# Two cross-attention layers with a quantised gated FFN and an expert FFN

A Trainium2 kernel in raw Bass, and a series of changes to it. Each change is traced through the code, then its result is given.

Each layer walks four batches of 512 tokens and runs 16-head cross-attention against 77 context positions, with heads taken in groups of three and a last group of one. Queries and keys are split into high and low parts, and DMAs stack these on partitions in `qst` and `kst`, together with a mask row and rows for the score maxima, so that one matmul yields masked, shifted scores. PE runs the matmuls and transposes into PSUM banks, ACT does the exponentials and copies, DVE does the splits, masks and reductions, and Pool and SP issue DMAs and small work. Job lists built by `order` fix each engine's program, and explicit semaphores with running counts order every hand-over. Between and beside the attention passes come a feed-forward block rounded to integers and a gated set of expert blocks.

## The inputs

The reference program's inputs, by name, type and shape:

~~~text
x: float32 [4, 512, 128]
ctx_768: float32 [4, 77, 96]
mask_BxS2_bf1: bool [4, 77]
L0_xattn_Wq: float32 [128, 128]
L0_xattn_bq: float32 [128]
L0_xattn_Wkv: float32 [256, 96]
L0_xattn_bkv: float32 [256]
L0_xattn_Wo: float32 [128, 128]
L0_xattn_bo: float32 [128]
L0_ffn_clip_x: float32 [1]
L0_ffn_clip_down: float32 [1]
L0_ffn_w_gate: float32 [352, 128]
L0_ffn_w_up: float32 [352, 128]
L0_ffn_w_down: float32 [128, 352]
L1_xattn_Wq: float32 [128, 128]
L1_xattn_Wk: float32 [96, 128]
L1_xattn_Wv: float32 [96, 128]
L1_xattn_Wo: float32 [128, 128]
L1_ffn_gate_w: float32 [8, 128]
L1_ffn_gate_b: float32 [8]
L1_ffn_rms_w: float32 [8]
L1_ffn_w1: float32 [8, 128, 256]
L1_ffn_b1: float32 [8, 256]
L1_ffn_w2: float32 [8, 256, 128]
L1_ffn_b2: float32 [8, 128]
~~~

## The kernel

This version passes the check below. Parts that the changes do not touch are left out, as marked.

~~~python
from contextlib import ExitStack
import numpy as np
import concourse.bass as bass
from concourse import mybir
F32 = mybir.dt.float32
F32R = mybir.dt.float32r
BF16 = mybir.dt.bfloat16
U8 = mybir.dt.uint8
ALU = mybir.AluOpType
ACT = mybir.ActivationFunctionType
AX = mybir.AxisListType
B, S, D = 4, 512, 128
NT = S // 128
M, MP = 77, 78
C = 96
H, HD = 16, 8
G, HG = 6, 3
HEADS = [3, 3, 3, 3, 3, 1]
COLS = [h * MP for h in HEADS]
KC = H * MP
PR = 117
KEYS = [(g, c) for c in range(2) for g in range(4)] + [(4, 0), (5, 0), (4, 1)]
NK = len(KEYS)
NA = 8
PAIRS = [(0, 1), (2, 3), (4, 5)]
NTOK = len(PAIRS) * NT
QR = HG * HD
MASKROW, MAXROW, KROWS = 3 * QR, 3 * QR + 1, 3 * QR + 1 + 2 * HG
VC = 32 * G
ROW0 = [QR * g for g in range(G - 1)] + [H * HD - QR]
STACK = [MAXROW + 2 * n for n in HEADS]
CP = 112
I0 = 352
IT = [128, 128, 96]
E, HE = 8, 256
NH = E * HE // 128
NE = NH * B
SCALE = float(HD) ** -0.5
NEG = -(2.0 ** 127)
MAGIC = 1.5 * 2.0 ** 23
QMAX = 127.0
HF = HR = 4
LN_EPS = 1e-5
EPS32 = float(np.finfo(np.float32).eps)
CW = 128 + HG + 1 + 2
AT = (
# ... lines 47 to 61 left out
BESIDE = dict(
# ... lines 63 to 73 left out
FFN = dict(
# ... lines 75 to 87 left out
    w2load=[-20.0],
)
LATE = (
    dict(ACT=dict(key=0.01, pva=0.467, pvb=0.467), DVE=dict(on=0.145), POOL={}, SP={}, PE={}),
    dict(ACT=dict(key=0.01, pva=0.467, pvb=0.467), DVE=dict(on=0.145, w1=1.5), POOL=dict(w1=0.7), SP={}, PE={}),
)
def order(L, engine):
    late = LATE[L][engine]
    jobs = [(16 * b + t + late.get(job, 0), job, b, part) for b in range(B) for job, times in AT[L].items() for part, t in enumerate(times)]
    jobs += [(t + late.get(job, 0), job, part, 0) for job, times in (FFN if L else BESIDE).items() for part, t in enumerate(times)]
    jobs.sort(key=lambda entry: entry[0])
    return [entry[1:] for entry in jobs]
def misc_banks():
# ... lines 101 to 116 left out
def act_banks():
    jobs = []
    for L in range(2):
        for job, b, j in order(L, "PE"):
            if job == "key":
                jobs.append(("key", B * L + b, j))
            elif job == "w1":
                jobs.append(("w1", 0, b))
    return {job: n % 2 for n, job in enumerate(jobs)}
def build(nc, a, out):
    with ExitStack() as ctx:
        def sb(name, shape, dt=F32):
            return ctx.enter_context(nc.sbuf_tensor(name, shape, dt))
        def earlier(name, shape, dt=F32):
            with nc.sbuf_tensor(name, shape, dt) as t:
                return t
        def ps(name):
            return ctx.enter_context(nc.psum_tensor(name, [128, 512], F32))
        def sem(name):
            return ctx.enter_context(nc.semaphore(name))
# ... lines 137 to 153 left out
        wk = ctxw[0:C + 1, B * MP:B * MP + 2 * D].rearrange("p (n d) -> p n d", n=2)
        wv = ctxw[0:C + 1, B * MP + 2 * D:].rearrange("p (n d) -> p n d", n=2)
        wqo = sb("wqo", [D, 4, D])
        wq, wo = wqo[:, 0:2, :], wqo[:, 2:4, :]
        bo = sb("bo_sb", [128, D])
        cmask = sb("cmask", [128, B, MP], U8)
        kst = sb("kst", [128, B, KC], F32R)
        vbd = sb("vbd", [PR, 2, B, 2, VC])
        qhi = sb("qhi", [128, 2, S], F32R)
        qlo = sb("qlo", [128, 2, S], F32R)
        qst = sb("qst", [128, 2, G, S], F32R)
        mx = sb("mx", [128, 2, NT, H, 2])
        mthi = sb("mthi", [2 * H, S], F32R)
        mthl = sb("mthl", [2 * H, 2, S], F32R)
        p = sb("p", [PR, NK, S])
        hbuf = earlier("hbuf", [128, 12 * S])
        h0 = hbuf[:, :].rearrange("p (b n c) -> p b n c", b=B, n=3)
# ... lines 171 to 214 left out
        NKB = 2 * B * HG * MP
        with nc.sbuf_tensor("karea", [128, NKB + 2 * B * MP], F32R) as karea, \
                nc.sbuf_tensor("kfarea", [128, B * MP + B * HG * MP], F32) as kfarea:
# ... lines 218 to 244 left out
        gate_bank, up_bank = tok + [pv, ysum], fun + misc
        down_bank = (pv, ysum)
        m_of, f_of = misc_banks(), act_banks()
        x_in = [sem(f"x_in{b}") for b in range(B)]
        s_names = (
            "consts_in bo_in ctx_in wkv_in vmask_in wq_in wqo_in krow_in qrow_in mask_in wffn_in clip_in w1_in w2_in gate_in "
            "const_set extra_ready ctxr_ready kt_put k_read k_first k_split vr_put v_set xb_set "
            "var_ready eps_self rstd_ready xn_ready xt_put xt_copied q_put q_hi q_lo "
            "tok_put tok_maxed mt_put mx_doubled mt_hi mt_split key_put p_ready pva_put pvb_put ova_copied ovb_copied on_put o_normed ot_put ot_copied "
            "att_put x_attended dve_self pool_self "
            "wq_rounded wqT_put wqT_copied sd_diag sd_put csc_ready "
            "part_max row_put row_max bc_put nt_put nt_copied ax_ready h_cleared gus_ready xq_ready xq_pool rq_ready xqt_copied g_put u_put silu_ready h_ready "
            "hq_f hq_ready d_put x_ffn w1_split w2_split b2_summed xt1_put x1_hi x1_lo lg_put lg_ms lg_r lg_d lg_e ng_ready "
            "w1_put gelu_ready h_hi h_lo w2_done yt_copied yT_put y_done out_done"
        )
        q = {n: sem(n) for n in s_names.split()}
        stack_q = [[sem(f"stack_q{i}_{g}") for g in range(G)] for i in range(2)]
        stack_m = [[sem(f"stack_m{i}_{g}") for g in range(G)] for i in range(2)]
        kst_in = [[sem(f"kst_in{i}_{g}") for g in range(G)] for i in range(3)]
        block = ctx.enter_context(nc.Block())
        def key_stack(queue, g, b0, b1_, landed):
            cols = slice(sum(COLS[:g]), sum(COLS[:g + 1]))
            for r, half in enumerate((0, 1, 0)):
                queue.dma_start(kst[QR * r:QR * r + QR, b0:b1_, cols].bitcast(F32),
                                kbd[ROW0[g]:ROW0[g] + QR, half, b0:b1_, 0:HEADS[g], :].rearrange("p b h j -> p b (h j)").bitcast(F32)
                                ).then_inc(landed[g], 16)
        @block.sync
        def _(sp):
            def x_load(b):
                sp.dma_start(x[:, NT * b:NT * b + NT, :], a["x"][b].rearrange("(p t) d -> p t d", t=NT)).then_inc(x_in[b], 16)
            x_load(0)
            sp.dma_start(wqo[:, 0, :], a["wqo"][:, 0, :]).then_inc(q["wq_in"], 16)
            x_load(1)
            sp.dma_start(wqo[:, 1:4, :], a["wqo"][:, 1:4, :]).then_inc(q["wqo_in"], 16)
            x_load(2)
            x_load(3)
            sp.wait_ge(q["k_first"], 1)
            for g in range(0, G, 2):
                key_stack(sp, g, 0, 1, kst_in[0])
            def late_loads():
                sp.dma_start(cmask[:, :, 0:M], a["mask"].partition_broadcast(128)).then_inc(q["mask_in"], 16)
                for w, src in ((wg0, a["w_gate"]), (wu0, a["w_up"])):
                    sp.dma_start(w[:, 0:2, :], src[0:256, :].rearrange("(t p) d -> p t d", p=128)).then_inc(q["wffn_in"], 16)
                    sp.dma_start(w[0:IT[2], 2, :], src[256:I0, :]).then_inc(q["wffn_in"], 16)
                sp.dma_start(wd0[:, :], a["w_down"]).then_inc(q["wffn_in"], 16)
                sp.dma_start(bo[:, :], a["bo"].partition_broadcast(128)).then_inc(q["bo_in"], 16)
                sp.dma_start(clip[:, :], a["clip"].partition_broadcast(128)).then_inc(q["clip_in"], 16)
            def move(dst, src, done):
                sp.dma_start(dst.bitcast(F32), src.bitcast(F32)).then_inc(done, 16)
            for L in range(2):
                if L == 1:
                    sp.wait_ge(q["k_split"], 2)
                    sp.wait_ge(q["key_put"], NK * B)
                    for g in range(G):
                        key_stack(sp, g, 0, B, kst_in[1])
                for job, b, _ in order(L, "SP"):
                    u = B * L + b
                    if job == "q":
                        sp.wait_ge(q["q_hi"], u + 1)
                        if u >= 2:
                            sp.wait_ge(q["key_put"], NK * (u - 1))
                        for g in range(G):
                            r = slice(ROW0[g], ROW0[g] + QR)
                            move(qst[0:QR, u % 2, g, :], qhi[r, u % 2, :], stack_q[u % 2][g])
                            if u > 0:
                                move(qst[QR:2 * QR, u % 2, g, :], qhi[r, u % 2, :], stack_q[u % 2][g])
                            if g == 0:
                                sp.wait_ge(q["q_lo"], u + 1)
                            move(qst[2 * QR:3 * QR, u % 2, g, :], qlo[r, u % 2, :], stack_q[u % 2][g])
                        if u == 0:
                            late_loads()
                    if job == "y":
                        sp.wait_ge(q["y_done"], b + 1)
                        sp.dma_start(out[b].rearrange("(p t) d -> p t d", t=NT), xn[:, NT * b:NT * b + NT, :]).then_inc(q["out_done"], 16)
            sp.wait_ge(q["out_done"], 16 * B)
        @block.gpsimd
        def _(pool):
            sent = {}
            def done(ins, name):
                sent[name] = sent.get(name, 0) + 1
                ins.then_inc(q[name], 1)
                pool.wait_ge(q[name], sent[name])
            def rstd_of(n):
                b = n % B
                pool.wait_ge(q["var_ready"], n + 1)
                done(nc.gpsimd.tensor_scalar(veps[:, b, :], mv[:, b, :, 1], LN_EPS, None, ALU.add), "eps_self")
                done(nc.gpsimd.tensor_tensor(rstd[:, b, :], veps[:, b, :], mhalf[:, 0:NT], ALU.pow), "rstd_ready")
            def max_rows(u):
                pool.wait_ge(q["mt_split"], u + 1)
                for g in range(G):
                    n = 2 * HEADS[g]
                    pool.dma_start(qst[MAXROW:MAXROW + n, u % 2, g, :].bitcast(F32), mthl[2 * HG * g:2 * HG * g + n, u % 2, :].bitcast(F32)
                                   ).then_inc(stack_m[u % 2][g], 16)
            def bias_added(b):
                pool.wait_ge(q["bo_in"], 16)
                pool.wait_ge(q["xn_ready"], b + 1)
                for t in range(NT):
                    done(nc.gpsimd.tensor_tensor(x[:, NT * b + t, :], x[:, NT * b + t, :], bo[:, :], ALU.add), "xb_set")
            def gate_loads():
                pool.dma_start(gwf[:, :], a["gate_wT"]).then_inc(q["gate_in"], 16)
                pool.dma_start(gb[:, :], a["gate_b"].partition_broadcast(128)).then_inc(q["gate_in"], 16)
                pool.dma_start(rw[:, :], a["rms_w"].partition_broadcast(128)).then_inc(q["gate_in"], 16)
                pool.dma_start(b1[:, :], a["b1"]).then_inc(q["gate_in"], 16)
                pool.dma_start(b2[:, :], a["b2"]).then_inc(q["gate_in"], 16)
            done(nc.gpsimd.memset(mhalf[:, :], -0.5), "pool_self")
            pool.dma_start(kst[MASKROW:KROWS, :, :].rearrange("p b k -> p (b k)"), a["krows"].bitcast(F32R)).then_inc(q["krow_in"], 16)
            pool.dma_start(qst[MASKROW:MASKROW + 1, :, :, :].rearrange("p s g c -> p (s g) c"), a["ones"].bitcast(F32R)).then_inc(q["qrow_in"], 16)
            for ap, value in ((ebase[:, :], float(np.e)), (magic[:, :], -MAGIC), (ones[:, :], 1.0), (axb[:, :, :], 0.0)):
                done(nc.gpsimd.memset(ap, value), "const_set")
            for job, b, _ in order(0, "POOL"):
                if job == "lnstat":
                    rstd_of(b)
                if job == "kstack" and b == 0:
                    pool.wait_ge(q["k_first"], 1)
                    for g in range(1, G, 2):
                        key_stack(pool, g, 0, 1, kst_in[0])
                if job == "kstack" and b == 1:
                    pool.wait_ge(q["k_split"], 1)
                    for g in range(G):
                        key_stack(pool, g, 1, B, kst_in[2])
                if job == "lnx0":
# ... lines 366 to 372 left out
                if job == "vr" and b == B - 1:
                    pool.dma_start(w1raw[:, :].rearrange("d (e h) -> d e h", e=E), a["w1"].rearrange("e d h -> d e h")).then_inc(q["w1_in"], 16)
            pool.wait_ge(q["extra_ready"], 1)
            pool.wait_ge(q["key_put"], NK * B)
            pool.wait_ge(q["krow_in"], 16)
            for g in range(G):
                n = HEADS[g]
                pool.dma_start(kst[MASKROW:MASKROW + 1, :, sum(COLS[:g]):sum(COLS[:g + 1])],
                               kextra.rearrange("p (b h j) -> p b h j", b=B, h=HG)[:, :, 0:n, :].rearrange("p b h j -> p b (h j)").bitcast(F32R)
                               ).then_inc(q["krow_in"], 16)
            pool.wait_ge(q["vr_put"], 2 * B)
            pool.wait_ge(q["v_set"], 2 * B)
            done(nc.gpsimd.memset(h0[96:128, :, 2, :], 0.0), "h_cleared")
            pool.wait_ge(q["rq_ready"], 1)
# ... lines 387 to 394 left out
            for g in range(G):
                pool.wait_ge(kst_in[1][g], 48)
            pool.wait_ge(q["krow_in"], 16 * (G + 1))
            pool.dma_start(w2raw[:, :].rearrange("p (n d) -> p n d", n=NH),
                           a["w2"].rearrange("e (s p) d -> p (e s) d", p=128)).then_inc(q["w2_in"], 16)
            for job, b, _ in order(1, "POOL"):
# ... lines 401 to 410 left out
                if job == "w1":
                    pool.wait_ge(q["gelu_ready"], b + 1)
                    if b >= HR:
                        pool.wait_ge(q["w2_done"], b - HR + 1)
                    nc.gpsimd.tensor_copy(hh[:, b % HR, :], hf[:, b % HF, :]).then_inc(q["h_hi"], 1)
                if job == "ga":
                    pool.wait_ge(q["lg_ms"], b + 1)
# ... lines 418 to 423 left out
        def _(act):
# ... lines 425 to 430 left out
            act.activation(ctxr, ctxt.rearrange("p (b j) -> p b j", b=B).unsqueeze(2).broadcast_to([C + 1, B, HG, MP]), ACT.Copy
                           ).then_inc(q["ctxr_ready"], 1)
            def weights_transposed(j):
                if j == 0:
# ... lines 435 to 442 left out
                if j < 2:
                    act.activation((wgT, wuT)[j][:, :], src[:, 0:I0], ACT.Identity, bias=magic[:, 0:1]).then_inc(q["wqT_copied"], 1)
                else:
                    act.activation(wdT[:, 0:2, :], src[:, 0:256].rearrange("p (t d) -> p t d", t=2), ACT.Identity, bias=magic[:, 0:1])
                    act.activation(wdT[0:IT[2], 2, :], src[0:IT[2], 256:384], ACT.Identity, bias=magic[0:IT[2], 0:1]).then_inc(q["wqT_copied"], 1)
            def attention(L):
                for job, b, j in order(L, "ACT"):
                    u = B * L + b
                    if job == "key":
                        g, c = KEYS[j]
                        w = min(PR, COLS[g])
                        act.wait_ge(q["key_put"], NK * u + j + 1)
                        if u >= 1:
                            act.wait_ge(q["pva_put"] if j < NA else q["pvb_put"], u)
                        act.activation(p[0:w, j, :], fun[f_of["key", u, j]][0:w, :], ACT.Exp, scale=SCALE).then_inc(q["p_ready"], 1)
                    if job == "xt":
                        act.wait_ge(q["xt_put"], u + 1)
                        if u >= 2:
                            act.wait_ge(q["q_put"], u - 1)
                        act.activation(xt[:, u % 2, :], misc[m_of["xt", L, b]][:, :], ACT.Copy).then_inc(q["xt_copied"], 1)
                    if job == "pva":
                        act.wait_ge(q["pva_put"], u + 1)
# ... lines 465 to 467 left out
                    if job == "pvb":
                        act.wait_ge(q["pvb_put"], u + 1)
                        if u >= 1:
                            act.wait_ge(q["on_put"], u)
                        act.activation(ovb, misc[m_of["pvb", L, b]][0:64, :], ACT.Copy).then_inc(q["ovb_copied"], 1)
                    if job == "q":
                        act.wait_ge(q["q_put"], u + 1)
                        if u >= 2:
                            for g in range(G):
                                act.wait_ge(stack_q[u % 2][g], 48 * (u // 2))
                        if u == 0:
                            act.wait_ge(q["consts_in"], 16)
                        act.activation(qhi[:, u % 2, :], misc[m_of["q", L, b]][:, :], ACT.Identity, bias=bq[:, L:L + 1]).then_inc(q["q_hi"], 1)
                        if u == 0:
                            act.wait_ge(q["q_hi"], 1)
                            for g in range(G):
                                r = slice(ROW0[g], ROW0[g] + QR)
                                act.dma_start(qst[QR:2 * QR, 0, g, :].bitcast(F32), qhi[r, 0, :].bitcast(F32)).then_inc(stack_q[0][g], 16)
                    if job == "ot":
                        act.wait_ge(q["ot_put"], u + 1)
                        if u >= 1:
                            act.wait_ge(q["att_put"], u)
                        act.activation(ot, misc[m_of["ot", L, b]][:, :], ACT.Copy).then_inc(q["ot_copied"], 1)
                    if job == "max":
                        act.wait_ge(q["mt_put"], u + 1)
                        if u >= 1:
                            act.wait_ge(q["mt_split"], u)
                        act.activation(mthi[:, :], misc[m_of["max", L, b]][0:2 * H, :], ACT.Copy).then_inc(q["mt_hi"], 1)
                    if job == "wqt":
                        weights_transposed(b)
# ... lines 498 to 502 left out
                    if job == "hround":
                        act.wait_ge(q["hq_f"], b + 1)
                        act.activation(hq[:, b, :, :], h0[:, b, :, :], ACT.Identity, bias=magic[:, 0:1]).then_inc(q["hq_ready"], 1)
                    if job == "x1":
                        act.wait_ge(q["xt1_put"], b + 1)
                        if b < 2:
                            act.wait_ge(q["x_ffn"], B)
                        else:
                            act.wait_ge(q["w1_put"], NH * (b - 1))
                            act.wait_ge(q["lg_put"], b - 1)
                        act.activation(xh1[:, b % 2, :], misc[m_of["x1", 0, b]][:, :], ACT.Copy).then_inc(q["x1_hi"], 1)
                    if job == "w1":
                        act.wait_ge(q["w1_put"], b + 1)
# ... lines 516 to 518 left out
                        if b >= HF:
                            act.wait_ge(q["h_lo"], b - HF + 1)
                        act.activation(hf[:, b % HF, :], fun[f_of["w1", 0, b]][:, :], ACT.Gelu, bias=b1[:, b % NH:b % NH + 1]).then_inc(q["gelu_ready"], 1)
                    if job == "yt":
                        act.wait_ge(q["w2_done"], NH * (b + 1))
# ... lines 524 to 529 left out
            def x_integers(b):
                if b < 2:
                    act.wait_ge(q["xq_ready"], b + 1)
                else:
                    act.wait_ge(q["xq_pool"], b - 1)
                act.activation(xqt[:, b, :], xn[:, NT * b:NT * b + NT, :].rearrange("p t d -> p (t d)"), ACT.Identity, bias=magic[:, 0:1]
                               ).then_inc(q["xqt_copied"], 1)
# ... lines 537 to 552 left out
        def _(dve):
            link_n = [0]
            def link(ins):
                link_n[0] += 1
                ins.then_inc(q["dve_self"], 1)
                dve.wait_ge(q["dve_self"], link_n[0])
            def ln_stats(n):
                b = n % B
                for t in range(NT):
                    ins = nc.vector.bn_stats(stats[:, b, t, :], x[:, NT * b + t, :])
                link(ins)
                for t in range(NT):
                    ins = nc.vector.bn_aggr(mv[:, b, t, :], stats[:, b, t, :])
                ins.then_inc(q["var_ready"], 1)
            def ln_apply(n):
                b = n % B
                dve.wait_ge(q["rstd_ready"], n + 1)
                for t in range(NT):
                    ins = nc.vector.tensor_scalar(xn[:, NT * b + t, :], x[:, NT * b + t, :], mv[:, b, t, 0:1],
                                                  rstd[:, b, t:t + 1], ALU.subtract, ALU.mult)
                ins.then_inc(q["xn_ready"], 1)
            def key_split(L):
                src = misc[m_of["keys", L, 0]][:, 0:B * MP]
                dve.wait_ge(q["kt_put"], L + 1)
                if L == 0:
                    dve.wait_ge(q["consts_in"], 16)
                    nc.vector.tensor_copy(kf, src).then_inc(q["k_read"], 1)
                else:
                    dve.wait_ge(q["mask_in"], 16)
                    link(nc.vector.memset(cmask[:, :, M:MP], 0))
                    for g in range(G):
                        dve.wait_ge(kst_in[0][g], 48)
                        dve.wait_ge(kst_in[2][g], 48)
                    nc.vector.tensor_tensor(kf, src, cmask[:, :, :].rearrange("p b j -> p (b j)"), ALU.mult).then_inc(q["k_read"], 1)
                dve.wait_ge(q["k_read"], L + 1)
                link(nc.vector.tensor_copy(khi, kf))
# ... lines 589 to 593 left out
            def keys_widened(b0, b1_):
                for half, src in enumerate((khi, klo)):
                    for h in range(HG):
                        ins = nc.vector.tensor_scalar(kbd[:, half, b0:b1_, h, :], src[:, b0 * MP:b1_ * MP].bitcast(F32).rearrange("p (b j) -> p b j", b=b1_ - b0),
                                                      kmask[:, h:h + 1], None, ALU.mult)
                return ins
            def v_blocks(L, b):
                src = misc[m_of[("vr0", "vr")[L], 0, b]][0:PR, 0:2 * VC].rearrange("p (c v) -> p c v", c=2)
                dve.wait_ge(q["vr_put"], B * L + b + 1)
                if L == 0 and b == 0:
                    dve.wait_ge(q["vmask_in"], 16)
                nc.vector.tensor_tensor(vbd[:, L, b], src, vmask, ALU.mult).then_inc(q["v_set"], 1)
            def extra_mask():
                dve.wait_ge(q["mask_in"], 16)
                row = kextra.rearrange("p (b h j) -> p b h j", b=B, h=HG)
                link(nc.vector.memset(kextra, 1.5 * NEG))
                for h in range(HG):
                    ins = nc.vector.tensor_scalar(row[:, :, h, 0:M], cmask[96:97, :, 0:M], -1.0, -NEG, ALU.add, ALU.mult)
                ins.then_inc(q["extra_ready"], 1)
            def weight_scales():
                dve.wait_ge(q["wffn_in"], 80)
                link(nc.vector.memset(wmx[:, :], 1.0))
                for j, w in ((0, wg0), (3, wu0)):
                    nc.vector.tensor_reduce(wmx[:, j:j + 2], w[:, 0:2, :], AX.X, ALU.max, apply_absolute_value=True)
                    nc.vector.tensor_reduce(wmx[0:IT[2], j + 2:j + 3], w[0:IT[2], 2, :], AX.X, ALU.max, apply_absolute_value=True)
                link(nc.vector.tensor_reduce(wmx[:, 6:7], wd0[:, :], AX.X, ALU.max, apply_absolute_value=True))
                link(nc.vector.tensor_scalar(wmx[:, :], wmx[:, :], 1.0 / QMAX, None, ALU.mult))
                link(nc.vector.reciprocal(rwm[:, :], wmx[:, :]))
            def weights_rounded():
                for j, w in ((0, wg0), (3, wu0)):
                    for t in range(3):
                        ins = nc.vector.tensor_scalar(w[0:IT[t], t, :], w[0:IT[t], t, :], rwm[0:IT[t], j + t:j + t + 1], MAGIC, ALU.mult, ALU.add)
                ins = nc.vector.tensor_scalar(wd0[:, :], wd0[:, :], rwm[:, 6:7], MAGIC, ALU.mult, ALU.add)
                ins.then_inc(q["wq_rounded"], 1)
                nc.vector.tensor_scalar(diag[:, :], ident, wmx[:, 6:7], None, ALU.mult).then_inc(q["sd_diag"], 1)
            def clip_scales():
                dve.wait_ge(q["csc_ready"], 1)
                link(nc.vector.tensor_scalar(eclip[:, :], eclip[:, :], 1.0, None, ALU.add))
                link(nc.vector.reciprocal(csc[:, :], eclip[:, :]))
                link(nc.vector.tensor_scalar(csc[:, :], csc[:, :], 1.0 / QMAX, None, ALU.mult))
            def attention(L):
                for job, b, j in order(L, "DVE"):
# ... lines 636 to 699 left out
                    if job == "kwide":
                        keys_widened(1, B).then_inc(q["k_split"], 1)
                    if job == "vr0":
                        v_blocks(0, b)
# ... lines 704 to 728 left out
                    if job == "x1":
                        dve.wait_ge(q["x1_hi"], b + 1)
                        nc.vector.tensor_tensor(xl1[:, b % 2, :], misc[m_of["x1", 0, b]][:, :], xh1[:, b % 2, :].bitcast(F32), ALU.subtract).then_inc(q["x1_lo"], 1)
                    if job == "w1":
                        dve.wait_ge(q["h_hi"], b + 1)
# ... lines 734 to 749 left out
            def hidden_rounded(b):
                v = h0[:, b, :, :]
                link(nc.vector.tensor_scalar(v, v, rqs[:, 1:2], QMAX, ALU.mult, ALU.min))
                nc.vector.tensor_scalar(v, v, -QMAX - 1.0, MAGIC, ALU.max, ALU.add).then_inc(q["hq_f"], 1)
                if b == 0:
                    dve.wait_ge(q["wqT_copied"], 4)
                    link(nc.vector.tensor_scalar(sdrow[:, :], sdrow[:, :], qs[:, 1:2], None, ALU.mult))
            def bc(ap):
                return ap.unsqueeze(2).broadcast_to([128, NT, E])
            def gate_a(b):
                dve.wait_ge(q["lg_put"], b + 1)
                if b >= 1:
                    dve.wait_ge(q["lg_e"], b)
                both = misc[m_of["lg", 0, b]][:, 0:2 * NT * E].rearrange("p (t s e) -> p t s e", t=NT, s=2)
                link(nc.vector.tensor_tensor(lg[:, :, :], both[:, :, 0, :], gb[:, :].unsqueeze(1).broadcast_to([128, NT, E]), ALU.add))
                link(nc.vector.tensor_tensor(lg[:, :, :], both[:, :, 1, :], lg[:, :, :], ALU.add))
                link(nc.vector.tensor_tensor(lq[:, :, :], lg[:, :, :], lg[:, :, :], ALU.mult))
                nc.vector.tensor_reduce(s4[:, 0, :], lq[:, :, :], AX.X, ALU.add).then_inc(q["lg_ms"], 1)
            def gate_b(b):
                dve.wait_ge(q["lg_r"], b + 1)
                link(nc.vector.tensor_tensor(lg[:, :, :], lg[:, :, :], bc(s4[:, 2, :]), ALU.mult))
                link(nc.vector.tensor_tensor(lg[:, :, :], lg[:, :, :], rw[:, :].unsqueeze(1).broadcast_to([128, NT, E]), ALU.mult))
                link(nc.vector.tensor_scalar(lg[:, :, :], lg[:, :, :], 2.0, None, ALU.mult))
                link(nc.vector.tensor_reduce(s4[:, 3, :], lg[:, :, :], AX.X, ALU.max))
                nc.vector.tensor_tensor(lg[:, :, :], lg[:, :, :], bc(s4[:, 3, :]), ALU.subtract).then_inc(q["lg_d"], 1)
            def gate_c(b):
                dve.wait_ge(q["lg_e"], b + 1)
                if b >= 2:
                    dve.wait_ge(q["y_done"], b - 1)
                link(nc.vector.tensor_reduce(s4[:, 4, :], lq[:, :, :], AX.X, ALU.add))
                link(nc.vector.reciprocal(s4[:, 4, :], s4[:, 4, :]))
                link(nc.vector.tensor_scalar(s4[:, 3, :], s4[:, 4, :], 1e-6, None, ALU.add))
                link(nc.vector.reciprocal(s4[:, 3, :], s4[:, 3, :]))
                nc.vector.tensor_tensor(ng[:, b % 2, :], s4[:, 4, :], s4[:, 3, :], ALU.mult).then_inc(q["ng_ready"], 1)
            def whole_max(j):
                bank = misc[m_of["gmax", j, 0]]
                dve.wait_ge(q["const_set"], 4)
                dve.wait_ge(q["ax_ready"], B)
                nc.vector.tensor_reduce(axm[:, j:j + 1], axb[:, j, :], AX.X, ALU.max).then_inc(q["part_max"], 1)
                dve.wait_ge(q["row_put"], j + 1)
                nc.vector.tensor_reduce(gm1[0:1, j:j + 1], bank[0:1, 0:128], AX.X, ALU.max).then_inc(q["row_max"], 1)
                dve.wait_ge(q["bc_put"], j + 1)
                link(nc.vector.tensor_scalar(qs[:, j:j + 1], bank[:, 256:257], csc[:, j:j + 1], None, ALU.mult))
                nc.vector.reciprocal(rqs[:, j:j + 1], qs[:, j:j + 1]).then_inc(q["rq_ready"], 1)
                dve.wait_ge(q["rq_ready"], j + 1)
            attention(0)
            whole_max(0)
            def x_rounded(b):
                v = xn[:, NT * b:NT * b + NT, :]
                dve.wait_ge(q["nt_copied"], b + 1)
                link(nc.vector.tensor_scalar(v, v, rqs[:, 0:1], QMAX, ALU.mult, ALU.min))
                nc.vector.tensor_scalar(v, v, -QMAX - 1.0, MAGIC, ALU.max, ALU.add).then_inc(q["xq_ready"], 1)
            x_rounded(0)
            for j in range(2):
# ... lines 804 to 818 left out
            whole_max(1)
            attention(1)
        @block.tensor
        def _(pe):
            mm = nc.tensor.matmul
            owner = [None, None]
            def misc_bank(job, L, b, name, count):
                i = m_of[job, L, b]
                if owner[i]:
                    pe.wait_ge(q[owner[i][0]], owner[i][1])
                owner[i] = (name, count)
                return misc[i]
            fun_owner = [None, None]
            def fun_bank(job, u, j, name, count):
                i = f_of[job, u, j]
                if fun_owner[i]:
                    pe.wait_ge(q[fun_owner[i][0]], fun_owner[i][1])
                fun_owner[i] = (name, count)
                return fun[i]
            def keys(L):
                bank = misc_bank("keys", L, 0, "k_read", L + 1)
                pe.wait_ge(q["ctx_in"], 16)
                if L == 1:
                    pe.wait_ge(q["wkv_in"], 16)
                mm(bank[:, 0:B * MP], wk[:, L, :], ctxt, start=True, stop=True).then_inc(q["kt_put"], 1)
            def values(L, b):
                bank = misc_bank(("vr0", "vr")[L], 0, b, "v_set", B * L + b + 1)
                pe.wait_ge(q["ctxr_ready"], 1)
                pe.wait_ge(q["wkv_in"], 16)
                rows = ctxr[:, b].rearrange("p h j -> p (h j)")
                for c in range(2):
                    ins = mm(bank[0:PR, VC * c:VC * c + VC], rows[:, PR * c:PR * c + PR], wv[:, L, :], start=True, stop=True)
                ins.then_inc(q["vr_put"], 1)
            def weights_transposed(j):
                bank = misc_bank("wqt", 0, j, "wqT_copied", j + 1)
# ... lines 854 to 860 left out
                if j == 2:
                    for t in range(3):
                        ins = nc.tensor.transpose(bank[0:IT[t], 128 * t:128 * t + 128], wd0[:, 128 * t:128 * t + IT[t]], ident)
                    ins.then_inc(q["wqT_put"], 1)
                if j == 3:
                    pe.wait_ge(q["sd_diag"], 1)
                    pe.wait_ge(q["const_set"], 4)
                    mm(bank[:, 0:D], ones[:, :], diag[:, :], start=True, stop=True).then_inc(q["sd_put"], 1)
            def transposed(bank, src, done):
                for t in range(NT):
                    ins = nc.tensor.transpose(bank[:, 128 * t:128 * t + 128], src[:, t, :], ident)
                ins.then_inc(done, 1)
            def attention(L):
                for job, b, j in order(L, "PE"):
# ... lines 875 to 879 left out
                            pe.wait_ge(q["consts_in"], 16)
                        transposed(bank, xn[:, NT * b:NT * b + NT, :], q["xt_put"])
                    if job == "tok":
                        pair, t = divmod(j, NT)
                        ring = tokens[L]
                        n = NTOK * b + j
                        if t == 0:
                            for g in PAIRS[pair]:
                                pe.wait_ge(stack_q[u % 2][g], 48 * (u // 2 + 1))
                                pe.wait_ge(kst_in[L][g], 48)
                                if L == 0 and b > 0:
                                    pe.wait_ge(kst_in[2][g], 48)
                            if j == 0:
                                pe.wait_ge(q["qrow_in"], 16)
                                pe.wait_ge(q["krow_in"], 16 if L == 0 else 16 * (G + 1))
                        if n >= len(ring):
                            pe.wait_ge(q["tok_maxed"], NTOK * B * L + n - len(ring) + 1)
                        bank, lo = ring[n % len(ring)], 0
                        for g in PAIRS[pair]:
                            k0 = sum(COLS[:g])
                            ins = mm(bank[:, lo:lo + COLS[g]], qst[0:MASKROW + 1, u % 2, g, 128 * t:128 * t + 128], kst[0:MASKROW + 1, b, k0:k0 + COLS[g]],
                                     start=True, stop=True)
                            lo += COLS[g]
                        ins.then_inc(q["tok_put"], 1)
                    if job == "key":
                        g, c = KEYS[j]
                        w, k0 = min(PR, COLS[g]), sum(COLS[:g]) + PR * c
                        if c == 0:
                            pe.wait_ge(stack_m[u % 2][g], 16 * (u // 2 + 1))
                        bank = fun_bank("key", u, j, "p_ready", NK * u + j + 1)
                        mm(bank[0:w, :], kst[0:STACK[g], b, k0:k0 + w], qst[0:STACK[g], u % 2, g, :], start=True, stop=True).then_inc(q["key_put"], 1)
                    if job == "pva":
                        pe.wait_ge(q["p_ready"], NK * u + NA)
                        pe.wait_ge(q["v_set"], B * L + b + 1)
                        if u >= 1:
                            pe.wait_ge(q["ova_copied"], u)
                        if u == B:
# ... lines 917 to 921 left out
                    if job == "pvb":
                        bank = misc_bank("pvb", L, b, "ovb_copied", u + 1)
                        pe.wait_ge(q["p_ready"], NK * u + NK)
                        pe.wait_ge(q["v_set"], B * L + b + 1)
                        mm(bank[0:32, :], vbd[:, L, b, 0, 128:160], p[:, NA, :], start=True, stop=False)
                        mm(bank[32:64, :], vbd[0:MP, L, b, 0, 160:192], p[0:MP, NA + 1, :], start=True, stop=True)
                        mm(bank[0:32, :], vbd[:, L, b, 1, 128:160], p[:, NA + 2, :], start=False, stop=True).then_inc(q["pvb_put"], 1)
                    if job == "q":
                        bank = misc_bank("q", L, b, "q_lo", u + 1)
                        pe.wait_ge(q["xt_copied"], u + 1)
                        pe.wait_ge(q["wq_in"], 16)
                        if u == B:
                            pe.wait_ge(q["wqo_in"], 16)
                        mm(bank[:, :], wq[:, L, :], xt[:, u % 2, :], start=True, stop=True).then_inc(q["q_put"], 1)
                    if job == "on":
                        bank = misc_bank("ona", L, b, "o_normed", u + 1)
# ... lines 938 to 940 left out
                        bank = misc_bank("onb", L, b, "o_normed", u + 1)
                        pe.wait_ge(q["ovb_copied"], u + 1)
                        for t in range(NT):
                            ins = nc.tensor.transpose(bank[:, 64 * t:64 * t + 64], ovb[:, 128 * t:128 * t + 128], ident[0:64, 0:64])
                        ins.then_inc(q["on_put"], 1)
                    if job == "ot":
                        pe.wait_ge(q["o_normed"], u + 1)
                        bank = misc_bank("ot", L, b, "ot_copied", u + 1)
                        transposed(bank, on, q["ot_put"])
                    if job == "wo":
                        bank = misc_bank("wo", L, b, "x_attended", u + 1)
                        pe.wait_ge(q["ot_copied"], u + 1)
                        pe.wait_ge(q["wqo_in"], 16)
                        for t in range(NT):
# ... lines 955 to 998 left out
                    if job == "w1":
# ... lines 1000 to 1007 left out
                        mm(bank[:, :], w1h[:, w], xl1[:, i, :], start=False, stop=False)
                        mm(bank[:, :], w1h[:, w], xh1[:, i, :], start=False, stop=True).then_inc(q["w1_put"], 1)
                    if job == "w2":
                        n, w = b, slice(128 * (b % NH), 128 * (b % NH) + 128)
# ... lines 1012 to 1019 left out
                        mm(ysum[:, :], w2h[:, w], hl[:, n % HR, :], start=False, stop=False)
                        mm(ysum[:, :], w2h[:, w], hh[:, n % HR, :], start=False, stop=last).then_inc(q["w2_done"], 1)
                    if job == "y":
                        bank = misc_bank("y", 0, b, "y_done", b + 1)
# ... lines 1024 to 1027 left out
            def whole_max(j):
                bank = misc_bank("gmax", j, 0, "rq_ready", j + 1)
                pe.wait_ge(q["part_max"], j + 1)
                mm(bank[0:1, 0:128], axm[:, j:j + 1], ident, start=True, stop=True).then_inc(q["row_put"], 1)
                pe.wait_ge(q["row_max"], j + 1)
                mm(bank[:, 256:257], ones[0:1, :], gm1[0:1, j:j + 1], start=True, stop=True).then_inc(q["bc_put"], 1)
            keys(0)
            attention(0)
            whole_max(0)
            for n in range(3 * B):
# ... lines 1038 to 1040 left out
                if n >= 4:
                    pe.wait_ge(q["silu_ready"], n - 3)
                mm(gate_bank[n % 4][0:w, :], wgT[:, lo:lo + w], xqt[:, b, :], start=True, stop=True).then_inc(q["g_put"], 1)
                if n >= 4:
                    pe.wait_ge(q["h_ready"], n - 3)
# ... lines 1046 to 1075 left out
VALS = [0, 0, 0, 0, 8, 0]
SUMS = [24, 24, 24, 24, 0, 8]
def kernel(**inputs):
# ... lines 1079 to 1118 left out
    for name, w in arrays.items():
        w = np.ascontiguousarray(w)
        feeds["in_" + name] = w
        aps[name] = nc.dram_tensor("in_" + name, w.shape, mybir.dt.from_np(w.dtype), kind="ExternalInput").ap()
    out = nc.dram_tensor("out_0", (B, S, D), F32, kind="ExternalOutput").ap()
# ... lines 1124 to 1127 left out
~~~

## The check

Each version is built for the chip and then run in the instruction-level simulator with its race detector on. The run must end, and the outputs must be finite and agree with the reference within bounds. A version can fail by a data race (a PSUM bank conflict among them), a semaphore race, a deadlock, NaN or inf, wrong values, a read of memory that it has not written, or a refusal by the build. The simulator fills memory that was never written with NaN and refuses most reads of bytes that still belong to an earlier tile.

## Change 1, to the kernel above

~~~diff
--- before.py
+++ after.py
@@ -278,9 +278,6 @@
             sp.dma_start(wqo[:, 1:4, :], a["wqo"][:, 1:4, :]).then_inc(q["wqo_in"], 16)
             x_load(2)
             x_load(3)
-            sp.wait_ge(q["k_first"], 1)
-            for g in range(0, G, 2):
-                key_stack(sp, g, 0, 1, kst_in[0])
             def late_loads():
                 sp.dma_start(cmask[:, :, 0:M], a["mask"].partition_broadcast(128)).then_inc(q["mask_in"], 16)
                 for w, src in ((wg0, a["w_gate"]), (wu0, a["w_up"])):
@@ -306,8 +303,7 @@
                         for g in range(G):
                             r = slice(ROW0[g], ROW0[g] + QR)
                             move(qst[0:QR, u % 2, g, :], qhi[r, u % 2, :], stack_q[u % 2][g])
-                            if u > 0:
-                                move(qst[QR:2 * QR, u % 2, g, :], qhi[r, u % 2, :], stack_q[u % 2][g])
+                            move(qst[QR:2 * QR, u % 2, g, :], qhi[r, u % 2, :], stack_q[u % 2][g])
                             if g == 0:
                                 sp.wait_ge(q["q_lo"], u + 1)
                             move(qst[2 * QR:3 * QR, u % 2, g, :], qlo[r, u % 2, :], stack_q[u % 2][g])
@@ -356,7 +352,7 @@
                     rstd_of(b)
                 if job == "kstack" and b == 0:
                     pool.wait_ge(q["k_first"], 1)
-                    for g in range(1, G, 2):
+                    for g in range(G):
                         key_stack(pool, g, 0, 1, kst_in[0])
                 if job == "kstack" and b == 1:
                     pool.wait_ge(q["k_split"], 1)
@@ -478,11 +474,6 @@
                         if u == 0:
                             act.wait_ge(q["consts_in"], 16)
                         act.activation(qhi[:, u % 2, :], misc[m_of["q", L, b]][:, :], ACT.Identity, bias=bq[:, L:L + 1]).then_inc(q["q_hi"], 1)
-                        if u == 0:
-                            act.wait_ge(q["q_hi"], 1)
-                            for g in range(G):
-                                r = slice(ROW0[g], ROW0[g] + QR)
-                                act.dma_start(qst[QR:2 * QR, 0, g, :].bitcast(F32), qhi[r, 0, :].bitcast(F32)).then_inc(stack_q[0][g], 16)
                     if job == "ot":
                         act.wait_ge(q["ot_put"], u + 1)
                         if u >= 1:
~~~

The change moves every first-layer `key_stack` call for batch 0 onto the Pool queue, and moves the first unit's copy of `qhi` into `qst[QR:2 * QR, 0, g, :]` from the ACT queue to the SP queue. Two things are to be checked: whether `stack_q[0][g]` reaches 48 only after all three copies land, and whether `kst_in[0][g]` reaches 48 for every group without a circular wait.

For u == 0 SP waits for `q_hi`, then issues three `move` calls per group, into rows 0:24, 24:48 and 48:72 of `qst`, with `q_lo` awaited ahead of the first low copy. Each adds 16, so `stack_q[0][g]` gets 3 × 16 = 48, the count `tok` awaits at u = 0. The next moves on that semaphore belong to u = 2. They need `q_hi` at 3, and ACT awaits `48 * (u // 2)` = 48 on every group before producing it. So 48 can only be the three copies of unit 0, all landed.

`key_stack` issues three DMAs of 16 each, one per entry of `(0, 1, 0)`, and `for g in range(G)` calls it once for each of the six groups, which gives every `kst_in[0][g]` 48. The calls stand behind `pool.wait_ge(q["k_first"], 1)`, where Pool issued groups 1, 3 and 5 before. Each entry of `PAIRS` holds an odd group, so every `tok` pair depended on that branch already. The even groups add no new wait, and SP and ACT each lose one.

Verdict: it passes the check.

Result: the version passed the check.

## Change 2, on top of change 1

~~~diff
--- before.py
+++ after.py
@@ -27,8 +27,6 @@
 QR = HG * HD
 MASKROW, MAXROW, KROWS = 3 * QR, 3 * QR + 1, 3 * QR + 1 + 2 * HG
 VC = 32 * G
-ROW0 = [QR * g for g in range(G - 1)] + [H * HD - QR]
-STACK = [MAXROW + 2 * n for n in HEADS]
 CP = 112
 I0 = 352
 IT = [128, 128, 96]
@@ -157,10 +155,12 @@
         wq, wo = wqo[:, 0:2, :], wqo[:, 2:4, :]
         bo = sb("bo_sb", [128, D])
         cmask = sb("cmask", [128, B, MP], U8)
+        kst_bare = earlier("kst_bare", [128, B, KC])
         kst = sb("kst", [128, B, KC], F32R)
         vbd = sb("vbd", [PR, 2, B, 2, VC])
         qhi = sb("qhi", [128, 2, S], F32R)
         qlo = sb("qlo", [128, 2, S], F32R)
+        qst_bare = earlier("qst_bare", [128, 2, G, S])
         qst = sb("qst", [128, 2, G, S], F32R)
         mx = sb("mx", [128, 2, NT, H, 2])
         mthi = sb("mthi", [2 * H, S], F32R)
@@ -248,7 +248,7 @@
         x_in = [sem(f"x_in{b}") for b in range(B)]
         s_names = (
             "consts_in bo_in ctx_in wkv_in vmask_in wq_in wqo_in krow_in qrow_in mask_in wffn_in clip_in w1_in w2_in gate_in "
-            "const_set extra_ready ctxr_ready kt_put k_read k_first k_split vr_put v_set xb_set "
+            "const_set zero_set extra_ready ctxr_ready kt_put k_read k_first k_split vr_put v_set xb_set "
             "var_ready eps_self rstd_ready xn_ready xt_put xt_copied q_put q_hi q_lo "
             "tok_put tok_maxed mt_put mx_doubled mt_hi mt_split key_put p_ready pva_put pvb_put ova_copied ovb_copied on_put o_normed ot_put ot_copied "
             "att_put x_attended dve_self pool_self "
@@ -263,10 +263,10 @@
         kst_in = [[sem(f"kst_in{i}_{g}") for g in range(G)] for i in range(3)]
         block = ctx.enter_context(nc.Block())
         def key_stack(queue, g, b0, b1_, landed):
-            cols = slice(sum(COLS[:g]), sum(COLS[:g + 1]))
+            n, cols = HEADS[g] * HD, slice(sum(COLS[:g]), sum(COLS[:g + 1]))
             for r, half in enumerate((0, 1, 0)):
-                queue.dma_start(kst[QR * r:QR * r + QR, b0:b1_, cols].bitcast(F32),
-                                kbd[ROW0[g]:ROW0[g] + QR, half, b0:b1_, 0:HEADS[g], :].rearrange("p b h j -> p b (h j)").bitcast(F32)
+                queue.dma_start(kst[QR * r:QR * r + n, b0:b1_, cols].bitcast(F32),
+                                kbd[QR * g:QR * g + n, half, b0:b1_, 0:HEADS[g], :].rearrange("p b h j -> p b (h j)").bitcast(F32)
                                 ).then_inc(landed[g], 16)
         @block.sync
         def _(sp):
@@ -300,13 +300,16 @@
                         sp.wait_ge(q["q_hi"], u + 1)
                         if u >= 2:
                             sp.wait_ge(q["key_put"], NK * (u - 1))
+                        if u == 0:
+                            sp.wait_ge(q["zero_set"], 1)
                         for g in range(G):
-                            r = slice(ROW0[g], ROW0[g] + QR)
-                            move(qst[0:QR, u % 2, g, :], qhi[r, u % 2, :], stack_q[u % 2][g])
-                            move(qst[QR:2 * QR, u % 2, g, :], qhi[r, u % 2, :], stack_q[u % 2][g])
+                            n = HEADS[g] * HD
+                            r = slice(QR * g, QR * g + n)
+                            move(qst[0:n, u % 2, g, :], qhi[r, u % 2, :], stack_q[u % 2][g])
+                            move(qst[QR:QR + n, u % 2, g, :], qhi[r, u % 2, :], stack_q[u % 2][g])
                             if g == 0:
                                 sp.wait_ge(q["q_lo"], u + 1)
-                            move(qst[2 * QR:3 * QR, u % 2, g, :], qlo[r, u % 2, :], stack_q[u % 2][g])
+                            move(qst[2 * QR:2 * QR + n, u % 2, g, :], qlo[r, u % 2, :], stack_q[u % 2][g])
                         if u == 0:
                             late_loads()
                     if job == "y":
@@ -343,6 +346,8 @@
                 pool.dma_start(b1[:, :], a["b1"]).then_inc(q["gate_in"], 16)
                 pool.dma_start(b2[:, :], a["b2"]).then_inc(q["gate_in"], 16)
             done(nc.gpsimd.memset(mhalf[:, :], -0.5), "pool_self")
+            nc.gpsimd.memset(kst_bare[0:KROWS, :, sum(COLS[:5]):KC], 0.0)
+            done(nc.gpsimd.memset(qst_bare[0:KROWS, :, G - 1, :], 0.0), "zero_set")
             pool.dma_start(kst[MASKROW:KROWS, :, :].rearrange("p b k -> p (b k)"), a["krows"].bitcast(F32R)).then_inc(q["krow_in"], 16)
             pool.dma_start(qst[MASKROW:MASKROW + 1, :, :, :].rearrange("p s g c -> p (s g) c"), a["ones"].bitcast(F32R)).then_inc(q["qrow_in"], 16)
             for ap, value in ((ebase[:, :], float(np.e)), (magic[:, :], -MAGIC), (ones[:, :], 1.0), (axb[:, :, :], 0.0)):
@@ -898,7 +903,7 @@
                         if c == 0:
                             pe.wait_ge(stack_m[u % 2][g], 16 * (u // 2 + 1))
                         bank = fun_bank("key", u, j, "p_ready", NK * u + j + 1)
-                        mm(bank[0:w, :], kst[0:STACK[g], b, k0:k0 + w], qst[0:STACK[g], u % 2, g, :], start=True, stop=True).then_inc(q["key_put"], 1)
+                        mm(bank[0:w, :], kst[0:KROWS, b, k0:k0 + w], qst[0:KROWS, u % 2, g, :], start=True, stop=True).then_inc(q["key_put"], 1)
                     if job == "pva":
                         pe.wait_ge(q["p_ready"], NK * u + NA)
                         pe.wait_ge(q["v_set"], B * L + b + 1)
~~~

The change copies only each group's own head rows into `kst` and `qst`, zeroes the last group's area through `kst_bare` and `qst_bare`, and drops `ROW0` and `STACK`. Two things are to be checked: whether the `kst_bare` memset finishes before DMAs write those bytes of `kst`, and whether all last-group rows in `0:KROWS` hold values readable through `kst` and `qst`.

Pool issues the `kst_bare` memset without an increment, then the `qst_bare` memset through `done`, which waits for `zero_set`. The Trainium skill's page "GPSIMD Engine Reference" says that an instruction completes when all eight cores are done, and that a core starts the next instruction once its share of the previous one is finished. The wait therefore covers both memsets. The `krows` DMA and Pool's `key_stack` calls come after it, so the first place holds.

`HEADS[5]` is 1, so n = 8. In group 5 the moves write rows 0:8, 24:32 and 48:56 of `qst`, the `a["ones"]` DMA writes row 72, and `max_rows` writes 73:75. Rows 8:24, 32:48 and 56:72 are written only under the name `qst_bare`. The `tok` matmul for g = 5 reads `qst[0:MASKROW + 1`, rows 0:73, and is refused because those bytes still belong to the earlier tensor.

`kst` has the same fault in its last 78 columns, but it is the moving operand there; the stationary `qst` is loaded first. Only the simulator's rule is broken: a chip would read the zeros.

Verdict: it reads memory that it has not written, or goes out of bounds.

Result: the version read memory that it had not written, or went out of bounds.

~~~text
RuntimeError: Attempt to read data for sbuf tensor qst (id: 27) accessed memory that's potentially conflicting with
  - qst_bare (line 129, 
~~~

## Change 3, on top of change 1

~~~diff
--- before.py
+++ after.py
@@ -157,10 +157,12 @@
         wq, wo = wqo[:, 0:2, :], wqo[:, 2:4, :]
         bo = sb("bo_sb", [128, D])
         cmask = sb("cmask", [128, B, MP], U8)
+        kst_bare = earlier("kst_bare", [128, B, KC])
         kst = sb("kst", [128, B, KC], F32R)
         vbd = sb("vbd", [PR, 2, B, 2, VC])
         qhi = sb("qhi", [128, 2, S], F32R)
         qlo = sb("qlo", [128, 2, S], F32R)
+        qst_bare = earlier("qst_bare", [128, 2, G, S])
         qst = sb("qst", [128, 2, G, S], F32R)
         mx = sb("mx", [128, 2, NT, H, 2])
         mthi = sb("mthi", [2 * H, S], F32R)
@@ -248,7 +250,7 @@
         x_in = [sem(f"x_in{b}") for b in range(B)]
         s_names = (
             "consts_in bo_in ctx_in wkv_in vmask_in wq_in wqo_in krow_in qrow_in mask_in wffn_in clip_in w1_in w2_in gate_in "
-            "const_set extra_ready ctxr_ready kt_put k_read k_first k_split vr_put v_set xb_set "
+            "const_set zero_set extra_ready ctxr_ready kt_put k_read k_first k_split vr_put v_set xb_set "
             "var_ready eps_self rstd_ready xn_ready xt_put xt_copied q_put q_hi q_lo "
             "tok_put tok_maxed mt_put mx_doubled mt_hi mt_split key_put p_ready pva_put pvb_put ova_copied ovb_copied on_put o_normed ot_put ot_copied "
             "att_put x_attended dve_self pool_self "
@@ -263,10 +265,10 @@
         kst_in = [[sem(f"kst_in{i}_{g}") for g in range(G)] for i in range(3)]
         block = ctx.enter_context(nc.Block())
         def key_stack(queue, g, b0, b1_, landed):
-            cols = slice(sum(COLS[:g]), sum(COLS[:g + 1]))
+            n, cols = HEADS[g] * HD, slice(sum(COLS[:g]), sum(COLS[:g + 1]))
             for r, half in enumerate((0, 1, 0)):
-                queue.dma_start(kst[QR * r:QR * r + QR, b0:b1_, cols].bitcast(F32),
-                                kbd[ROW0[g]:ROW0[g] + QR, half, b0:b1_, 0:HEADS[g], :].rearrange("p b h j -> p b (h j)").bitcast(F32)
+                queue.dma_start(kst[QR * r:QR * r + n, b0:b1_, cols].bitcast(F32),
+                                kbd[QR * g:QR * g + n, half, b0:b1_, 0:HEADS[g], :].rearrange("p b h j -> p b (h j)").bitcast(F32)
                                 ).then_inc(landed[g], 16)
         @block.sync
         def _(sp):
@@ -300,13 +302,16 @@
                         sp.wait_ge(q["q_hi"], u + 1)
                         if u >= 2:
                             sp.wait_ge(q["key_put"], NK * (u - 1))
+                        if u == 0:
+                            sp.wait_ge(q["zero_set"], 1)
                         for g in range(G):
-                            r = slice(ROW0[g], ROW0[g] + QR)
-                            move(qst[0:QR, u % 2, g, :], qhi[r, u % 2, :], stack_q[u % 2][g])
-                            move(qst[QR:2 * QR, u % 2, g, :], qhi[r, u % 2, :], stack_q[u % 2][g])
+                            n = HEADS[g] * HD
+                            r = slice(QR * g, QR * g + n)
+                            move(qst[0:n, u % 2, g, :], qhi[r, u % 2, :], stack_q[u % 2][g])
+                            move(qst[QR:QR + n, u % 2, g, :], qhi[r, u % 2, :], stack_q[u % 2][g])
                             if g == 0:
                                 sp.wait_ge(q["q_lo"], u + 1)
-                            move(qst[2 * QR:3 * QR, u % 2, g, :], qlo[r, u % 2, :], stack_q[u % 2][g])
+                            move(qst[2 * QR:2 * QR + n, u % 2, g, :], qlo[r, u % 2, :], stack_q[u % 2][g])
                         if u == 0:
                             late_loads()
                     if job == "y":
@@ -343,6 +348,8 @@
                 pool.dma_start(b1[:, :], a["b1"]).then_inc(q["gate_in"], 16)
                 pool.dma_start(b2[:, :], a["b2"]).then_inc(q["gate_in"], 16)
             done(nc.gpsimd.memset(mhalf[:, :], -0.5), "pool_self")
+            nc.gpsimd.memset(kst_bare[0:KROWS, :, sum(COLS[:5]):KC], 0.0)
+            done(nc.gpsimd.memset(qst_bare[0:KROWS, :, G - 1, :], 0.0), "zero_set")
             pool.dma_start(kst[MASKROW:KROWS, :, :].rearrange("p b k -> p (b k)"), a["krows"].bitcast(F32R)).then_inc(q["krow_in"], 16)
             pool.dma_start(qst[MASKROW:MASKROW + 1, :, :, :].rearrange("p s g c -> p (s g) c"), a["ones"].bitcast(F32R)).then_inc(q["qrow_in"], 16)
             for ap, value in ((ebase[:, :], float(np.e)), (magic[:, :], -MAGIC), (ones[:, :], 1.0), (axb[:, :, :], 0.0)):
@@ -898,7 +905,7 @@
                         if c == 0:
                             pe.wait_ge(stack_m[u % 2][g], 16 * (u // 2 + 1))
                         bank = fun_bank("key", u, j, "p_ready", NK * u + j + 1)
-                        mm(bank[0:w, :], kst[0:STACK[g], b, k0:k0 + w], qst[0:STACK[g], u % 2, g, :], start=True, stop=True).then_inc(q["key_put"], 1)
+                        mm(bank[0:w, :], kst[0:KROWS, b, k0:k0 + w], qst[0:KROWS, u % 2, g, :], start=True, stop=True).then_inc(q["key_put"], 1)
                     if job == "pva":
                         pe.wait_ge(q["p_ready"], NK * u + NA)
                         pe.wait_ge(q["v_set"], B * L + b + 1)
~~~

The change narrows the `kst` and `qst` copies to each group's own head rows, zeroes the last group's area through two aliases, and makes key matmuls read `0:KROWS`. Two things are to be checked: whether the bytes zeroed through `kst_bare` and `qst_bare` are those read through `kst` and `qst`, and whether `zero_set` orders both memsets before every later write there.

`earlier` enters and leaves `with nc.sbuf_tensor`, so the space of `qst_bare`, 2 × 6 × 512 × 4 = 24576 bytes per partition, is released before `qst` of equal size is allocated over it. The memset zeroes rows 0:79 of group 5 under the name `qst_bare`. With n = 8 the moves rewrite only rows 0:8, 24:32 and 48:56 through `qst`, and the `a["ones"]` DMA rewrites row 72. Rows 8:24, 32:48 and 56:72 stay with `qst_bare`. The `tok` matmul for g = 5 reads `qst[0:MASKROW + 1`, rows 0:73, and the simulator refuses bytes owned by an earlier tile.

`kst` has the same gap in columns 1170:1248. In that matmul it is the moving operand, and the stationary `qst` is loaded first.

`zero_set` is incremented by the second memset, and Pool's cores take the two memsets in order, so one wait covers both. SP waits for it at u == 0 before any move, and Pool's DMAs stand behind `done`. The order holds; only the ownership rule is broken, and a chip would read zeros.

Verdict: it reads memory that it has not written, or goes out of bounds.

Result: the version read memory that it had not written, or went out of bounds.

~~~text
RuntimeError: Attempt to read data for sbuf tensor qst (id: 27) accessed memory that's potentially conflicting with
  - qst_bare (line 131, 
~~~

## Change 4, to the kernel above

~~~diff
--- before.py
+++ after.py
@@ -91,6 +91,7 @@
     dict(ACT=dict(key=0.01, pva=0.467, pvb=0.467), DVE=dict(on=0.145), POOL={}, SP={}, PE={}),
     dict(ACT=dict(key=0.01, pva=0.467, pvb=0.467), DVE=dict(on=0.145, w1=1.5), POOL=dict(w1=0.7), SP={}, PE={}),
 )
+FILL = ({}, {})
 def order(L, engine):
     late = LATE[L][engine]
     jobs = [(16 * b + t + late.get(job, 0), job, b, part) for b in range(B) for job, times in AT[L].items() for part, t in enumerate(times)]
@@ -248,7 +249,7 @@
         x_in = [sem(f"x_in{b}") for b in range(B)]
         s_names = (
             "consts_in bo_in ctx_in wkv_in vmask_in wq_in wqo_in krow_in qrow_in mask_in wffn_in clip_in w1_in w2_in gate_in "
-            "const_set extra_ready ctxr_ready kt_put k_read k_first k_split vr_put v_set xb_set "
+            "ones_set const_set extra_ready ctxr_ready kt_put k_read k_first k_split vr_put v_set xb_set "
             "var_ready eps_self rstd_ready xn_ready xt_put xt_copied q_put q_hi q_lo "
             "tok_put tok_maxed mt_put mx_doubled mt_hi mt_split key_put p_ready pva_put pvb_put ova_copied ovb_copied on_put o_normed ot_put ot_copied "
             "att_put x_attended dve_self pool_self "
@@ -346,10 +347,11 @@
                 pool.dma_start(rw[:, :], a["rms_w"].partition_broadcast(128)).then_inc(q["gate_in"], 16)
                 pool.dma_start(b1[:, :], a["b1"]).then_inc(q["gate_in"], 16)
                 pool.dma_start(b2[:, :], a["b2"]).then_inc(q["gate_in"], 16)
+            done(nc.gpsimd.memset(ones[:, :], 1.0), "ones_set")
             done(nc.gpsimd.memset(mhalf[:, :], -0.5), "pool_self")
             pool.dma_start(kst[MASKROW:KROWS, :, :].rearrange("p b k -> p (b k)"), a["krows"].bitcast(F32R)).then_inc(q["krow_in"], 16)
             pool.dma_start(qst[MASKROW:MASKROW + 1, :, :, :].rearrange("p s g c -> p (s g) c"), a["ones"].bitcast(F32R)).then_inc(q["qrow_in"], 16)
-            for ap, value in ((ebase[:, :], float(np.e)), (magic[:, :], -MAGIC), (ones[:, :], 1.0), (axb[:, :, :], 0.0)):
+            for ap, value in ((ebase[:, :], float(np.e)), (magic[:, :], -MAGIC), (axb[:, :, :], 0.0)):
                 done(nc.gpsimd.memset(ap, value), "const_set")
             for job, b, _ in order(0, "POOL"):
                 if job == "lnstat":
@@ -783,7 +785,7 @@
                 nc.vector.tensor_tensor(ng[:, b % 2, :], s4[:, 4, :], s4[:, 3, :], ALU.mult).then_inc(q["ng_ready"], 1)
             def whole_max(j):
                 bank = misc[m_of["gmax", j, 0]]
-                dve.wait_ge(q["const_set"], 4)
+                dve.wait_ge(q["const_set"], 3)
                 dve.wait_ge(q["ax_ready"], B)
                 nc.vector.tensor_reduce(axm[:, j:j + 1], axb[:, j, :], AX.X, ALU.max).then_inc(q["part_max"], 1)
                 dve.wait_ge(q["row_put"], j + 1)
@@ -822,11 +824,18 @@
         def _(pe):
             mm = nc.tensor.matmul
             owner = [None, None]
+            def filled(bank, L, job, b, part=0):
+                n = FILL[L].get((job, b, part), 0)
+                if n:
+                    pe.wait_ge(q["ones_set"], 1)
+                for _ in range(n):
+                    mm(bank[:, 0:128], ones[:, :], ones[:, :], start=True, stop=True)
             def misc_bank(job, L, b, name, count):
                 i = m_of[job, L, b]
                 if owner[i]:
                     pe.wait_ge(q[owner[i][0]], owner[i][1])
                 owner[i] = (name, count)
+                filled(misc[i], L, job, b)
                 return misc[i]
             fun_owner = [None, None]
             def fun_bank(job, u, j, name, count):
@@ -834,6 +843,7 @@
                 if fun_owner[i]:
                     pe.wait_ge(q[fun_owner[i][0]], fun_owner[i][1])
                 fun_owner[i] = (name, count)
+                filled(fun[i], int(job == "w1" or u >= B), job, j if job == "w1" else u % B, 0 if job == "w1" else j)
                 return fun[i]
             def keys(L):
                 bank = misc_bank("keys", L, 0, "k_read", L + 1)
@@ -864,7 +874,7 @@
                     ins.then_inc(q["wqT_put"], 1)
                 if j == 3:
                     pe.wait_ge(q["sd_diag"], 1)
-                    pe.wait_ge(q["const_set"], 4)
+                    pe.wait_ge(q["ones_set"], 1)
                     mm(bank[:, 0:D], ones[:, :], diag[:, :], start=True, stop=True).then_inc(q["sd_put"], 1)
             def transposed(bank, src, done):
                 for t in range(NT):
@@ -883,6 +893,10 @@
                         pair, t = divmod(j, NT)
                         ring = tokens[L]
                         n = NTOK * b + j
+                        if n >= len(ring):
+                            pe.wait_ge(q["tok_maxed"], NTOK * B * L + n - len(ring) + 1)
+                        bank, lo = ring[n % len(ring)], 0
+                        filled(bank, L, "tok", b, j)
                         if t == 0:
                             for g in PAIRS[pair]:
                                 pe.wait_ge(stack_q[u % 2][g], 48 * (u // 2 + 1))
@@ -892,9 +906,6 @@
                             if j == 0:
                                 pe.wait_ge(q["qrow_in"], 16)
                                 pe.wait_ge(q["krow_in"], 16 if L == 0 else 16 * (G + 1))
-                        if n >= len(ring):
-                            pe.wait_ge(q["tok_maxed"], NTOK * B * L + n - len(ring) + 1)
-                        bank, lo = ring[n % len(ring)], 0
                         for g in PAIRS[pair]:
                             k0 = sum(COLS[:g])
                             ins = mm(bank[:, lo:lo + COLS[g]], qst[0:MASKROW + 1, u % 2, g, 128 * t:128 * t + 128], kst[0:MASKROW + 1, b, k0:k0 + COLS[g]],
@@ -904,9 +915,9 @@
                     if job == "key":
                         g, c = KEYS[j]
                         w, k0 = min(PR, COLS[g]), sum(COLS[:g]) + PR * c
+                        bank = fun_bank("key", u, j, "p_ready", NK * u + j + 1)
                         if c == 0:
                             pe.wait_ge(stack_m[u % 2][g], 16 * (u // 2 + 1))
-                        bank = fun_bank("key", u, j, "p_ready", NK * u + j + 1)
                         mm(bank[0:w, :], kst[0:STACK[g], b, k0:k0 + w], qst[0:STACK[g], u % 2, g, :], start=True, stop=True).then_inc(q["key_put"], 1)
                     if job == "pva":
                         pe.wait_ge(q["p_ready"], NK * u + NA)
@@ -944,8 +955,8 @@
                             ins = nc.tensor.transpose(bank[:, 64 * t:64 * t + 64], ovb[:, 128 * t:128 * t + 128], ident[0:64, 0:64])
                         ins.then_inc(q["on_put"], 1)
                     if job == "ot":
+                        bank = misc_bank("ot", L, b, "ot_copied", u + 1)
                         pe.wait_ge(q["o_normed"], u + 1)
-                        bank = misc_bank("ot", L, b, "ot_copied", u + 1)
                         transposed(bank, on, q["ot_put"])
                     if job == "wo":
                         bank = misc_bank("wo", L, b, "x_attended", u + 1)
~~~

The change adds a `filled` helper driven by an empty `FILL` table, sets `ones` under a new semaphore `ones_set`, and takes PSUM banks before some operand waits. Two things are to be checked: whether every wait on `const_set` can be met by three increments, and whether the reordered waits for `tok`, `key` and `ot` still cover bank release and operands without a circular wait.

Pool's loop now has three entries, `ebase`, `magic` and `axb`, so `const_set` ends at 3. The printed waits follow: DVE's `whole_max` awaits 3, which covers `axb`, the buffer it reduces, and PE's `weights_transposed` awaits `ones_set` at 1. `ones` is set first, and `done` holds Pool until that memset completes, so any count of `const_set` also implies `ones`. PE's `whole_max` reads `ones[0:1, :]` after `row_max`, which DVE adds behind its `const_set` wait, so that reader is ordered too.

`FILL = ({}, {})` makes `n` 0 in every `filled` call, so it emits neither a wait nor a matmul. In `tok`, the `tok_maxed` wait moves ahead of the `stack_q`, `kst_in`, `qrow_in` and `krow_in` waits. In `key`, the bank wait precedes `stack_m`; in `ot`, it precedes `o_normed`. No PE matmul or transpose stands between the swapped waits, so the same set must be met before the same matmul, and no increment is held back that was free before. The owner tables are updated in the same call order, which keeps each bank's awaited count.

Verdict: it passes the check.

Result: the version passed the check.

## Change 5, on top of change 1

~~~diff
--- before.py
+++ after.py
@@ -263,10 +263,10 @@
         kst_in = [[sem(f"kst_in{i}_{g}") for g in range(G)] for i in range(3)]
         block = ctx.enter_context(nc.Block())
         def key_stack(queue, g, b0, b1_, landed):
-            cols = slice(sum(COLS[:g]), sum(COLS[:g + 1]))
+            n, cols = HEADS[g] * HD, slice(sum(COLS[:g]), sum(COLS[:g + 1]))
             for r, half in enumerate((0, 1, 0)):
-                queue.dma_start(kst[QR * r:QR * r + QR, b0:b1_, cols].bitcast(F32),
-                                kbd[ROW0[g]:ROW0[g] + QR, half, b0:b1_, 0:HEADS[g], :].rearrange("p b h j -> p b (h j)").bitcast(F32)
+                queue.dma_start(kst[QR * r:QR * r + n, b0:b1_, cols].bitcast(F32),
+                                kbd[QR * g:QR * g + n, half, b0:b1_, 0:HEADS[g], :].rearrange("p b h j -> p b (h j)").bitcast(F32)
                                 ).then_inc(landed[g], 16)
         @block.sync
         def _(sp):
~~~

The change makes `key_stack` copy `HEADS[g] * HD` rows starting at `QR * g` instead of `QR` rows starting at `ROW0[g]`. Two things are to be checked: whether every row of `kst` that the `tok` and `key` matmuls read in the last group's columns has been written, and whether that group's rows of `kst` and `qst` hold the same head channels.

`HEADS[5]` is 1 and `HD` is 8, so for g = 5 `n` is 8. The three copies write rows 0:8, 24:32 and 48:56 of `kst` in columns 1170:1248. The other printed writers of `kst` are the `a["krows"]` DMA on rows 72:79 and the `kextra` DMA on row 72. Rows 8:24, 32:48 and 56:72 of those columns are never written. PE's `tok` matmul reads `kst[0:MASKROW + 1, b, k0:k0 + COLS[g]]`, which is rows 0:73, with 48 of them unwritten. Its `kst_in[0][5]` wait is met, because three DMAs still add 48, so nothing stops the read. The `key` matmul for that group reads rows 0:75 across the same gap.

The query side still uses `ROW0[5]` = 104, so rows 0:24 of `qst` hold channels 104 to 127. The key copy starts at `QR * g` = 120, so rows 0:8 of `kst` hold channels 120 to 127 against query channels 104 to 111. That second fault would give wrong scores, but the unwritten rows are read in the same matmul, before any output can be compared.

Verdict: it reads memory that it has not written, or goes out of bounds.

Result: the version read memory that it had not written, or went out of bounds.

~~~text
RuntimeError: Attempt to read data for sbuf tensor kst (id: 21) accessed memory that's partially uninitialized
~~~
